# A change to a kernel

A Trainium2 kernel in Tile. Each change is traced through the code before it is run; then its result is given, and at the end why.

## The inputs

The reference program's inputs, by name, type and shape:

~~~text
x: float32 [4, 1024, 256]
ctx_1024: float32 [4, 77, 256]
_lenS2: int32 [4]
L0_attn_ln_w: float32 [256]
L0_attn_ln_b: float32 [256]
L0_attn_Wq: float32 [256, 256]
L0_attn_Wk: float32 [256, 256]
L0_attn_Wv: float32 [256, 512]
L0_attn_conv_q: float32 [256, 4]
L0_attn_conv_k: float32 [256, 4]
L0_attn_conv_v: float32 [512, 4]
L0_attn_Wb: float32 [256, 4]
L0_attn_Wa: float32 [256, 4]
L0_attn_A_log: float32 [4]
L0_attn_dt_bias: float32 [4]
L0_attn_Wg: float32 [256, 512]
L0_attn_norm_w: float32 [128]
L0_attn_Wo: float32 [512, 256]
L0_xattn_Wq: float32 [256, 1024]
L0_xattn_Wk: float32 [256, 1024]
L0_xattn_Wv: float32 [256, 1024]
L0_xattn_Wo: float32 [1024, 256]
L0_xattn_q_norm_w: float32 [64]
L0_xattn_k_norm_w: float32 [64]
L0_ffn_router_w: float32 [8, 256]
L0_ffn_gate_w: float32 [8, 256, 512]
L0_ffn_gate_b: float32 [8, 512]
L0_ffn_up_w: float32 [8, 256, 512]
L0_ffn_up_b: float32 [8, 512]
L0_ffn_down_w: float32 [8, 512, 256]
L0_ffn_down_b: float32 [8, 256]
~~~

## The kernel

This version passes the check below.

~~~python
from contextlib import ExitStack
import numpy as np
import concourse.bass as bass
import concourse.tile as tile
from concourse import mybir
from concourse._compat import with_exitstack
F32 = mybir.dt.float32
I32 = mybir.dt.int32
AF = mybir.ActivationFunctionType
ALU = mybir.AluOpType
AX = mybir.AxisListType
PSUM = bass.MemoryType.PSUM
P = 128
B, T, D = 4, 1024, 256
NS = T // P
KC = D // P
H, HK, HV = 4, 64, 128
DV = H * HV
NCH = (2 * D + DV) // P
NQK = 2 * D // P
KCONV = 4
HALO = KCONV - 1
XH, XD, SC = 16, 64, 77
XC = XH * XD // P
NE, FF = 8, 512
FC = FF // P
EPS = 1e-5
LEVELS = (2, 4, 8, 16, 32, 64)
C_LNW, C_LNB = 0, KC
C_CONV = 2 * KC
C_XQ = C_CONV + NCH * KCONV
C_XK = C_XQ + 1
C_GB = C_XK + 1
C_UB = C_GB + NE * FC
NCOLS = C_UB + NE * FC
R_ALOG, R_DT, R_NW = 0, H, 2 * H
NROWS = 2 * H + HV
K_ID, K_LE, K_GT, K_NGE, K_ONE, K_M1, K_M1T = range(7)
K_LEV = 7
NSQ = K_LEV + len(LEVELS)
N_POS, N_PART, N_HEAD = 0, SC, SC + 1
N_LT = N_HEAD + 2
NNARROW = N_LT + NE * NE
def _consts():
    k = np.arange(P)[:, None]
    c = np.arange(P)[None, :]
    def level(m):
        return (k // m == c // m + 1) & ((c // m) % 2 == 0)
    sq = np.zeros((NSQ, P, P), np.float32)
    sq[K_ID] = k == c
    sq[K_LE] = k <= c
    sq[K_GT] = k > c
    sq[K_NGE] = -1.0 * (c >= k)
    sq[K_ONE] = 1.0
    sq[K_M1] = level(1)
    sq[K_M1T] = level(1).T
    for n, m in enumerate(LEVELS):
        sq[K_LEV + n] = level(m)
    narrow = np.zeros((P, NNARROW), np.float32)
    narrow[:, N_POS : N_POS + SC] = np.arange(SC)
    narrow[:, N_PART] = np.arange(P)
    narrow[:, N_HEAD : N_HEAD + 2] = k // XD == np.arange(2)
    e = np.arange(NE)
    narrow[:, N_LT:] = (e[None, :] < e[:, None]).reshape(-1)
    return np.ascontiguousarray(sq.transpose(1, 0, 2)), narrow
@with_exitstack
def kernel_body(ctx: ExitStack, tc: tile.TileContext, a: dict, out: bass.AP, upto=3):
    nc = tc.nc
    mm = nc.tensor.matmul
    def bc(ap, shape):
        return ap.to_broadcast(shape)
    const = ctx.enter_context(tc.tile_pool(name="const", bufs=1))
    keep = ctx.enter_context(tc.tile_pool(name="keep", bufs=1))
    ps_pool = ctx.enter_context(tc.tile_pool(name="ps", bufs=8, space=PSUM))
    def bank(name):
        return ps_pool.tile([P, 512], F32, tag="bank", name=name)
    sq = const.tile([P, NSQ, P], F32, name="sq")
    nc.sync.dma_start(out=sq, in_=a["consts"])
    nw = const.tile([P, NNARROW], F32, name="nw")
    nc.sync.dma_start(out=nw, in_=a["narrow"])
    cols = const.tile([P, NCOLS], F32, name="cols")
    nc.sync.dma_start(out=cols, in_=a["cols"])
    rows = const.tile([P, NROWS], F32, name="rows")
    nc.sync.dma_start(out=rows, in_=a["rows"])
    ident, le, gt, nge, ones = (sq[:, n, :] for n in (K_ID, K_LE, K_GT, K_NGE, K_ONE))
    nhalf = const.tile([P, 64], F32, name="nhalf")
    nc.gpsimd.memset(nhalf, -0.5)
    xs = []
    for i in range(NS):
        xt = keep.tile([P, B, D], F32, tag=f"xs{i}", name=f"xs{i}")
        nc.sync.dma_start(out=xt, in_=a["x"][:, i * P : (i + 1) * P, :].rearrange("b p d -> p b d"))
        xs.append(xt)
    def rsqrt(pool, src, n, eps, scale, name):
        r = pool.tile([P, n], F32, tag=name, name=name, bufs=4)
        nc.vector.tensor_scalar(r, src, scale, eps, ALU.mult, ALU.add)
        nc.gpsimd.tensor_tensor(r, r, nhalf[:, :n], ALU.pow)
        return r
    def moments(pool, src, name):
        st = pool.tile([P, 6], F32, tag=f"st{name}", name=f"st{name}", bufs=4)
        mv = pool.tile([P, 2], F32, tag=f"mv{name}", name=f"mv{name}", bufs=4)
        nc.vector.bn_stats(st, src)
        nc.vector.bn_aggr(mv, st)
        return mv
    def layernorm(pool, dst, src, name):
        mv = moments(pool, src, name)
        r = rsqrt(pool, mv[:, 1:2], 1, EPS, 1.0, f"rs{name}")
        nc.vector.tensor_scalar(dst, src, mv[:, 0:1], r, ALU.subtract, ALU.mult)
    def dump():
        for i in range(NS):
            nc.sync.dma_start(
                out=out[:, i * P : (i + 1) * P, :].rearrange("b p d -> p b d"), in_=xs[i]
            )
    def interleave(*gens):
        gens = list(gens)
        while gens:
            for g in list(gens):
                if next(g, gens) is gens:
                    gens.remove(g)
    scan_scope, proj_scope = ExitStack(), ExitStack()
    wp = scan_scope.enter_context(tc.tile_pool(name="dw", bufs=1))
    wk = scan_scope.enter_context(tc.tile_pool(name="dwk", bufs=2))
    slab = scan_scope.enter_context(tc.tile_pool(name="dslab", bufs=2))
    pj = proj_scope.enter_context(tc.tile_pool(name="pj", bufs=1, side="right"))
    wqkv = pj.tile([P, KC, NCH * P], F32, name="wqkv")
    wba = pj.tile([P, KC, 2 * H], F32, name="wba")
    off = 0
    for name, n in (("L0_attn_Wq", D), ("L0_attn_Wk", D), ("L0_attn_Wv", DV)):
        nc.scalar.dma_start(
            out=wqkv[:, :, off : off + n], in_=a[name].rearrange("(c p) n -> p c n", p=P)
        )
        off += n
    nc.scalar.dma_start(out=wba, in_=a["wba"].rearrange("(c p) n -> p c n", p=P))
    wg = wp.tile([P, KC, DV], F32, name="wg")
    nc.scalar.dma_start(out=wg, in_=a["L0_attn_Wg"].rearrange("(c p) n -> p c n", p=P))
    wo = wp.tile([P, H, D], F32, name="wo")
    nc.scalar.dma_start(out=wo, in_=a["L0_attn_Wo"].rearrange("(h p) n -> p h n", p=P))
    nega = pj.tile([P, H], F32, name="nega")
    nc.scalar.activation(nega, rows[:, R_ALOG : R_ALOG + H], AF.Exp)
    nc.vector.tensor_scalar(nega, nega, 1e30, -1.0, ALU.min, ALU.mult)
    state = []
    for b in range(B):
        s = wp.tile([P, 2, 2 * HV], F32, tag=f"state{b}", name=f"state{b}")
        nc.gpsimd.memset(s, 0.0)
        state.append(s)
    halo = pj.tile([P, NCH, B, HALO], F32, name="halo")
    nc.gpsimd.memset(halo, 0.0)
    def project(i, made):
        nT = slab.tile([P, KC, B * P], F32, tag="nT", name="nT")
        nrm = []
        for b in range(B):
            n = pj.tile([P, D], F32, tag="nrm", name="nrm", bufs=4)
            layernorm(slab, n, xs[i][:, b, :], "a")
            nrm.append(n)
        for c in range(KC):
            pt = bank("pt")
            for b in range(B):
                nc.tensor.transpose(
                    pt[:, b * P : (b + 1) * P], nrm[b][:, c * P : (c + 1) * P], ident
                )
            yield
            nc.vector.tensor_scalar(
                nT[:, c, :],
                pt,
                cols[:, C_LNW + c : C_LNW + c + 1],
                cols[:, C_LNB + c : C_LNB + c + 1],
                ALU.mult,
                ALU.add,
            )
        pb = bank("pb")
        pba = pb[:, 0 : B * 2 * H].rearrange("p (b n) -> p b n", b=B)
        for b in range(B):
            for kc in range(KC):
                mm(
                    pba[:, b, :],
                    lhsT=nT[:, kc, b * P : (b + 1) * P],
                    rhs=wba[:, kc, :],
                    start=kc == 0,
                    stop=kc == KC - 1,
                )
        yield
        def small(name):
            return slab.tile([P, B, H], F32, tag=name, name=name)
        beta, za, u, s, s2, p, g = (small(n) for n in ("beta", "za", "u", "s", "s2", "p", "g"))
        nc.scalar.activation(beta, pba[:, :, 0:H], AF.Exp, scale=-1.0)
        nc.vector.tensor_tensor(
            za,
            pba[:, :, H : 2 * H],
            bc(rows[:, R_DT : R_DT + H].unsqueeze(1), [P, B, H]),
            ALU.add,
        )
        nc.vector.tensor_scalar_add(beta, beta, 1.0)
        nc.vector.reciprocal(beta, beta)
        nc.vector.scalar_tensor_tensor(u, za, -1.0, za, ALU.mult, ALU.max)
        nc.scalar.activation(u, u, AF.Exp, scale=-1.0)
        nc.vector.tensor_scalar_add(s, u, 2.0)
        nc.vector.reciprocal(s, s)
        nc.vector.tensor_tensor(s, s, u, ALU.mult)
        nc.vector.tensor_tensor(s2, s, s, ALU.mult)
        nc.vector.tensor_scalar_mul(p, s2, 1.0 / 17)
        for k in (15, 13, 11, 9, 7, 5, 3):
            nc.vector.scalar_tensor_tensor(p, p, 1.0 / k, s2, ALU.add, ALU.mult)
        nc.vector.scalar_tensor_tensor(p, p, 1.0, s, ALU.add, ALU.mult)
        nc.vector.tensor_scalar_max(za, za, 0.0)
        nc.vector.scalar_tensor_tensor(g, p, 2.0, za, ALU.mult, ALU.add)
        nc.vector.tensor_tensor(g, g, bc(nega.unsqueeze(1), [P, B, H]), ALU.mult)
        nc.vector.tensor_scalar_max(g, g, -1e30)
        pd = bank("pd")
        for n, m in enumerate((le, gt, ones)):
            mm(
                pd[:, n * B * H : (n + 1) * B * H],
                lhsT=m,
                rhs=g.rearrange("p b h -> p (b h)"),
                start=True,
                stop=True,
            )
        yield
        ex = slab.tile([P, 3, B, H], F32, tag="ex", name="ex")
        nc.scalar.activation(ex.rearrange("p n b h -> p (n b h)"), pd[:, 0 : 3 * B * H], AF.Exp)
        nb, cw, cd = (small(n) for n in ("nb", "cw", "cd"))
        nc.vector.tensor_scalar_mul(nb, beta, -1.0)
        nc.vector.tensor_scalar_mul(cw, ex[:, 0], -1.0)
        nc.vector.tensor_tensor(cd, ex[:, 1], beta, ALU.mult)
        el = slab.tile([P, B, 2], F32, tag="el", name="el")
        whole = ex[:, 2].rearrange("p b (r q) -> p b r q", q=2)
        for par in range(2):
            h0 = par * HK
            nc.vector.tensor_copy(el[h0 : h0 + HK], whole[h0 : h0 + HK, :, :, par])
        chans = []
        for c in range(NCH):
            pp = bank("pp")
            for kc in range(KC):
                mm(
                    pp,
                    lhsT=wqkv[:, kc, c * P : (c + 1) * P],
                    rhs=nT[:, kc, :],
                    start=kc == 0,
                    stop=kc == KC - 1,
                )
            yield
            pre = pj.tile([P, B, HALO + P], F32, tag="pre", name="pre", bufs=3)
            nc.gpsimd.tensor_copy(pre[:, :, 0:HALO], halo[:, c])
            nc.scalar.copy(pre[:, :, HALO:], pp.rearrange("p (b t) -> p b t", b=B))
            nc.gpsimd.tensor_copy(halo[:, c], pre[:, :, P : P + HALO])
            acc = pj.tile([P, B, P], F32, tag="acc", name="acc", bufs=2)
            w0 = C_CONV + c * KCONV
            nc.vector.tensor_scalar_mul(acc, pre[:, :, 0:P], cols[:, w0 : w0 + 1])
            for j in range(1, KCONV):
                nc.vector.scalar_tensor_tensor(
                    acc, pre[:, :, j : j + P], cols[:, w0 + j : w0 + j + 1], acc, ALU.mult, ALU.add
                )
            ch = pj.tile([P, B, P], F32, tag=f"ch{c}", name="ch")
            nc.scalar.activation(ch, acc, AF.Silu)
            chans.append(ch)
        made.update(nT=nT, chans=chans, g=g, ex=ex, nb=nb, cw=cw, cd=cd, el=el)
    def work(name, shape, **kw):
        return wk.tile(shape, F32, tag=name, name=name, **kw)
    def scale(dst, src, by, n):
        nc.gpsimd.tensor_tensor(dst, src, bc(by.unsqueeze(2), [P, H, n]), ALU.mult)
    def prepare(b, made, t):
        g, ex, chans = made["g"], made["ex"], made["chans"]
        pt = bank("ptok")
        for c in range(NQK):
            nc.tensor.transpose(pt[:, c * P : (c + 1) * P], chans[c][:, b, :], ident)
        gm = work("gm", [P, H, P], bufs=1)
        nc.gpsimd.tensor_tensor(
            gm, bc(le.unsqueeze(1), [P, H, P]), bc(g[:, b, :].unsqueeze(2), [P, H, P]), ALU.mult
        )
        yield
        pt3 = pt.rearrange("p (h d) -> p h d", d=HK)
        sqr = work("sqr", [P, 2 * H, HK])
        nc.scalar.activation(sqr, pt3, AF.Square)
        ss = slab.tile([P, 2 * H], F32, tag="ss", name="ss", bufs=4)
        nc.vector.tensor_reduce(ss, sqr, AX.X, ALU.add)
        rr = rsqrt(slab, ss, 2 * H, 1e-6, 1.0, "rr")
        nc.gpsimd.tensor_scalar_mul(rr[:, 0:H], rr[:, 0:H], HK**-0.5)
        pe = bank("pe")
        mm(pe, lhsT=gt, rhs=gm.rearrange("p h t -> p (h t)"), start=True, stop=True)
        ee = work("ee", [P, H, 2, P])
        nc.scalar.activation(ee[:, :, 0, :], pe.rearrange("p (h t) -> p h t", h=H), AF.Exp)
        scale(ee[:, :, 0, :], ee[:, :, 0, :], made["nb"][:, b, :], P)
        nc.gpsimd.tensor_tensor(
            ee[:, :, 1, :], ee[:, :, 0, :], bc(nge.unsqueeze(1), [P, H, P]), ALU.mult
        )
        yield
        qk = work("qk", [P, 2 * H, HK])
        nc.vector.tensor_tensor(qk, pt3, bc(rr.unsqueeze(2), [P, 2 * H, HK]), ALU.mult)
        t["kw"], t["kd"] = work("kw", [P, H, HK], bufs=4), work("kd", [P, H, HK], bufs=4)
        qd = work("qd", [P, H, HK])
        scale(qd, qk[:, :H], ex[:, 0, b, :], HK)
        scale(t["kw"], qk[:, H:], made["cw"][:, b, :], HK)
        scale(t["kd"], qk[:, H:], made["cd"][:, b, :], HK)
        pv = bank("pv")
        for c in range(H):
            nc.tensor.transpose(pv[:, c * P : (c + 1) * P], chans[NQK + c][:, b, :], ident)
        yield
        t["vt"] = work("vt", [P, H, HV], bufs=4)
        nc.scalar.copy(t["vt"].rearrange("p h v -> p (h v)"), pv)
        pq = bank("pq")
        for r in range(2):
            for n, h0 in enumerate((H, 0)):
                nc.tensor.transpose(
                    pq[:, (2 * r + n) * P : (2 * r + n + 1) * P],
                    qk[:, h0 + 2 * r : h0 + 2 * r + 2, :].rearrange("p h d -> p (h d)"),
                    ident,
                )
        yield
        kqT = work("kqT", [P, 2, 2, P])
        nc.scalar.copy(kqT.rearrange("p r n t -> p (r n t)"), pq)
        pqd = bank("pqd")
        for r in range(2):
            nc.tensor.transpose(
                pqd[:, r * P : (r + 1) * P],
                qd[:, 2 * r : 2 * r + 2, :].rearrange("p h d -> p (h d)"),
                ident,
            )
        yield
        t["qdT"] = work("qdT", [P, 2, P], bufs=4)
        nc.scalar.copy(t["qdT"].rearrange("p r t -> p (r t)"), pqd[:, 0 : 2 * P])
        t["bp"] = bp = work("bp", [P, H, 2, P], bufs=4)
        for par in range(2):
            h0 = par * HK
            pk = bank("pk")
            for r in range(2):
                mm(
                    pk[:, r * 2 * P : (r + 1) * 2 * P],
                    lhsT=kqT[h0 : h0 + HK, r, 0, :],
                    rhs=kqT[h0 : h0 + HK, r, :, :].rearrange("p n t -> p (n t)"),
                    start=True,
                    stop=True,
                )
            yield
            nc.vector.tensor_tensor(
                bp.rearrange("p (r q) n t -> p r q (n t)", q=2)[:, :, par, :],
                pk.rearrange("p (r x) -> p r x", r=2),
                ee.rearrange("p (r q) n t -> p r q (n t)", q=2)[:, :, par, :],
                ALU.mult,
            )
    def invert(t):
        bp = t["bp"]
        pw = bank("pw")
        for h in range(H):
            nc.tensor.transpose(pw[:, h * P : (h + 1) * P], bp[:, h, 0, :], ident)
        tr = work("tr", [P, H, P], bufs=4)
        t["tt"] = tt = work("tt", [P, H, P], bufs=4)
        ib = bc(ident.unsqueeze(1), [P, H, P])
        m1, m1t = (bc(sq[:, n, :].unsqueeze(1), [P, H, P]) for n in (K_M1, K_M1T))
        nc.gpsimd.tensor_tensor(tt, bp[:, :, 0, :], m1t, ALU.mult)
        nc.gpsimd.tensor_tensor(tt, tt, ib, ALU.add)
        yield
        nc.vector.tensor_tensor(tr, pw.rearrange("p (h t) -> p h t", h=H), m1, ALU.mult)
        nc.vector.tensor_tensor(tr, tr, ib, ALU.add)
        for n, m in enumerate(LEVELS):
            def half(x, k, m=m):
                return x.rearrange("p h (j k m) -> p h j k m", k=2, m=m)[:, :, :, k, :]
            pl = bank("pl")
            for h in range(H):
                mm(
                    pl[:, h * HK : (h + 1) * HK],
                    lhsT=bp[:, h, 0, :],
                    rhs=half(tr, 0)[:, h],
                    start=True,
                    stop=True,
                )
            p1 = work("p1", [P, H, P], bufs=4)
            nc.gpsimd.memset(half(p1, 1), 0.0)
            yield
            mask = half(sq[:, K_LEV + n : K_LEV + n + 1, :], 0)
            nc.vector.tensor_tensor(
                half(p1, 0),
                pl[:, 0 : H * HK].rearrange("p (h j m) -> p h j m", h=H, m=m),
                bc(mask, [P, H, HK // m, m]),
                ALU.mult,
            )
            pu = bank("pu")
            for h in range(H):
                if m < P // 2:
                    mm(
                        pu[:, h * HK : (h + 1) * HK],
                        lhsT=tt[:, h, :],
                        rhs=half(p1, 0)[:, h],
                        start=True,
                        stop=True,
                    )
                mm(
                    pu[:, (H + h) * HK : (H + h + 1) * HK],
                    lhsT=p1[:, h, :],
                    rhs=half(tt, 1)[:, h],
                    start=True,
                    stop=True,
                )
            yield
            for k, x in ((0, tr), (1, tt)):
                if k == 1 or m < P // 2:
                    nc.vector.tensor_tensor(
                        half(x, k),
                        half(x, k),
                        pu[:, k * H * HK : (k + 1) * H * HK].rearrange(
                            "p (h j m) -> p h j m", h=H, m=m
                        ),
                        ALU.add,
                    )
    def scan(i, b, made, t):
        tt, bp, nT = t["tt"], t["bp"], made["nT"]
        pwt = bank("pwt")
        for h in range(H):
            h0 = (h % 2) * HK
            mm(
                pwt[h0 : h0 + HK, (h // 2) * P : (h // 2 + 1) * P],
                lhsT=t["kw"][:, h, :],
                rhs=tt[:, h, :],
                start=True,
                stop=True,
            )
        yield
        wt = work("wt", [P, 2, P])
        nc.scalar.copy(wt.rearrange("p r t -> p (r t)"), pwt[:, 0 : 2 * P])
        py = bank("py")
        for h in range(H):
            mm(
                py[:, h * HV : (h + 1) * HV],
                lhsT=tt[:, h, :],
                rhs=t["vt"][:, h, :],
                start=h == 0,
                stop=False,
            )
        for r in range(2):
            mm(
                py[:, r * 2 * HV : (r + 1) * 2 * HV],
                lhsT=wt[:, r, :],
                rhs=state[b][:, r, :],
                start=False,
                stop=r == 1,
            )
        yield
        y = work("p1", [P, H, HV], bufs=4)
        nc.vector.tensor_copy(y.rearrange("p h v -> p (h v)"), py)
        po = bank("po")
        for r in range(2):
            mm(
                po[:, r * 2 * HV : (r + 1) * 2 * HV],
                lhsT=t["qdT"][:, r, :],
                rhs=state[b][:, r, :],
                start=r == 0,
                stop=False,
            )
        for h in range(H):
            mm(
                po[:, h * HV : (h + 1) * HV],
                lhsT=bp[:, h, 1, :],
                rhs=y[:, h, :],
                start=False,
                stop=h == H - 1,
            )
        pst = bank("pst")
        for h in range(H):
            h0 = (h % 2) * HK
            mm(
                pst[h0 : h0 + HK, (h // 2) * HV : (h // 2 + 1) * HV],
                lhsT=t["kd"][:, h, :],
                rhs=y[:, h, :],
                start=True,
                stop=True,
            )
        for h in range(H):
            r, q = h // 2, h % 2
            s = state[b][q * HK : (q + 1) * HK, r, q * HV : (q + 1) * HV]
            nc.vector.scalar_tensor_tensor(
                s,
                s,
                made["el"][q * HK : (q + 1) * HK, b, r : r + 1],
                pst[q * HK : (q + 1) * HK, r * HV : (r + 1) * HV],
                ALU.mult,
                ALU.add,
            )
        yield
        po3 = po.rearrange("p (h v) -> p h v", h=H)
        osq = work("sqr", [P, H, HV])
        nc.scalar.activation(osq, po3, AF.Square)
        so = slab.tile([P, H], F32, tag="so", name="so", bufs=4)
        nc.vector.tensor_reduce(so, osq, AX.X, ALU.add)
        ro = rsqrt(slab, so, H, EPS, 1.0 / HV, "ro")
        yield
        pg = bank("pg")
        for kc in range(KC):
            mm(
                pg,
                lhsT=nT[:, kc, b * P : (b + 1) * P],
                rhs=wg[:, kc, :],
                start=kc == 0,
                stop=kc == KC - 1,
            )
        sg = work("sg", [P, H, HV])
        nc.scalar.activation(sg, pg.rearrange("p (h v) -> p h v", h=H), AF.Silu)
        nc.gpsimd.tensor_tensor(
            sg, sg, bc(rows[:, R_NW : R_NW + HV].unsqueeze(1), [P, H, HV]), ALU.mult
        )
        og = work("tr", [P, H, HV], bufs=4)
        nc.vector.tensor_tensor(og, po3, bc(ro.unsqueeze(2), [P, H, HV]), ALU.mult)
        nc.gpsimd.tensor_tensor(og, og, sg, ALU.mult)
        yield
        pot = bank("pot")
        for h in range(H):
            nc.tensor.transpose(pot[:, h * P : (h + 1) * P], og[:, h, :], ident)
        yield
        ot = work("tt", [P, H, P], bufs=4)
        nc.scalar.copy(ot.rearrange("p h t -> p (h t)"), pot)
        px = bank("px")
        for h in range(H):
            mm(px[:, 0:D], lhsT=ot[:, h, :], rhs=wo[:, h, :], start=h == 0, stop=h == H - 1)
        yield
        x1 = work("x1", [P, D])
        nc.vector.scalar_tensor_tensor(x1, xs[i][:, b, :], 2.0, px[:, 0:D], ALU.mult, ALU.add)
        layernorm(slab, xs[i][:, b, :], x1, "b")
    made = [{} for _ in range(NS)]
    interleave(project(0, made[0]))
    for i in range(NS):
        t = [{} for _ in range(B)]
        for b in range(0, B, 2):
            interleave(prepare(b, made[i], t[b]), prepare(b + 1, made[i], t[b + 1]))
        ahead = [project(i + 1, made[i + 1])] if i + 1 < NS else []
        interleave(*ahead, *(invert(t[b]) for b in range(B)))
        interleave(*(scan(i, b, made[i], t[b]) for b in range(B)))
        if i + 2 == NS:
            proj_scope.close()
            xw_scope, xkv_scope = ExitStack(), ExitStack()
            xw = xw_scope.enter_context(tc.tile_pool(name="xw", bufs=1, side="right"))
            xkv = xkv_scope.enter_context(tc.tile_pool(name="xkv", bufs=1, side="right"))
            xwq = xw.tile([P, KC, XH * XD], F32, name="xwq")
            xwo = xw.tile([P, XC, D], F32, name="xwo")
            xwk = xkv.tile([P, KC, XH * XD], F32, name="xwk")
            xwv = xkv.tile([P, KC, XH * XD], F32, name="xwv")
            for w, n in ((xwk, "Wk"), (xwv, "Wv"), (xwq, "Wq"), (xwo, "Wo")):
                nc.sync.dma_start(
                    out=w, in_=a[f"L0_xattn_{n}"].rearrange("(c p) n -> p c n", p=P)
                )
    scan_scope.close()
    if upto == 1:
        xw_scope.close(), xkv_scope.close()
        return dump()
    ew = ctx.enter_context(tc.tile_pool(name="ew", bufs=2))
    def expert_weights(e):
        gw = ew.tile([P, KC, FF], F32, tag="gw", name="gw")
        uw = ew.tile([P, KC, FF], F32, tag="uw", name="uw")
        dw = ew.tile([P, FC, D], F32, tag="dw", name="dw")
        for w, n in ((gw, "gate_w"), (uw, "up_w"), (dw, "down_w")):
            nc.sync.dma_start(out=w, in_=a[f"L0_ffn_{n}"][e].rearrange("(c p) n -> p c n", p=P))
        return gw, uw, dw
    weights = {}
    x_scope = ExitStack()
    xk = x_scope.enter_context(tc.tile_pool(name="xk", bufs=1))
    xp = x_scope.enter_context(tc.tile_pool(name="xp", bufs=2))
    kbd = xk.tile([P, XC, B, 2 * SC], F32, name="kbd")
    nc.gpsimd.memset(kbd, 0.0)
    vs = xk.tile([SC, B, XH * XD], F32, name="vs")
    ctx_scope = ExitStack()
    cp = ctx_scope.enter_context(tc.tile_pool(name="cp", bufs=2))
    cx = cp.tile([SC, B, D], F32, name="cx", bufs=1)
    nc.sync.dma_start(out=cx, in_=a["ctx_1024"].rearrange("b s d -> s b d"))
    leni = cp.tile([P, B], I32, name="leni", bufs=1)
    nc.sync.dma_start(out=leni, in_=a["lens"])
    for e in range(2):
        weights[e] = expert_weights(e)
    lens = xk.tile([P, B], F32, name="lens")
    nc.vector.tensor_copy(lens, leni)
    alive = xk.tile([SC, B], F32, name="alive")
    nc.vector.tensor_scalar(alive, lens[:SC], nw[:SC, N_PART : N_PART + 1], None, ALU.is_gt)
    bias = xk.tile([P, B, SC], F32, name="bias")
    for b in range(B):
        nc.vector.tensor_scalar(
            bias[:, b, :], nw[:, N_POS : N_POS + SC], lens[:, b : b + 1], -1e9, ALU.is_ge, ALU.mult
        )
    wqk = xk.tile([P, 1], F32, name="wqk")
    nc.vector.tensor_tensor(wqk, cols[:, C_XQ : C_XQ + 1], cols[:, C_XK : C_XK + 1], ALU.mult)
    cT = cp.tile([P, KC, B * SC], F32, name="cT", bufs=1)
    for c in range(KC):
        pt = bank("pc")
        for b in range(B):
            nc.tensor.transpose(
                pt[:, b * SC : (b + 1) * SC], cx[:, b, c * P : (c + 1) * P], ident[:SC, :SC]
            )
        nc.vector.tensor_copy(cT[:, c, :], pt[:, 0 : B * SC])
    def context(b):
        def projected(w, j):
            ps = bank("pkv")
            for kc in range(KC):
                mm(
                    ps[:SC, :],
                    lhsT=cT[:, kc, b * SC : (b + 1) * SC],
                    rhs=w[:, kc, j * 512 : (j + 1) * 512],
                    start=kc == 0,
                    stop=kc == KC - 1,
                )
            return ps[:SC, :]
        for j in range(2):
            pv = projected(xwv, j)
            yield
            nc.scalar.copy(vs[:, b, j * 512 : (j + 1) * 512], pv)
        for j in range(2):
            pk = projected(xwk, j)
            yield
            pk3 = pk.rearrange("p (h d) -> p h d", d=XD)
            ksq = cp.tile([SC, XH // 2, XD], F32, tag="ksq", name="ksq")
            nc.scalar.activation(ksq, pk3, AF.Square)
            ks = cp.tile([SC, XH // 2], F32, tag="ks", name="ks")
            nc.vector.tensor_reduce(ks, ksq, AX.X, ALU.add)
            kr = cp.tile([SC, XH // 2], F32, tag="kr", name="kr")
            nc.vector.tensor_scalar(kr, ks, 1.0 / XD, EPS, ALU.mult, ALU.add)
            nc.gpsimd.tensor_tensor(kr, kr, nhalf[:SC, : XH // 2], ALU.pow)
            nc.gpsimd.tensor_scalar_mul(kr, kr, alive[:, b : b + 1])
            kn = cp.tile([SC, XH // 2, XD], F32, tag="kn", name="kn", bufs=4)
            nc.vector.tensor_tensor(kn, pk3, bc(kr.unsqueeze(2), [SC, XH // 2, XD]), ALU.mult)
            yield
            pt = bank("pkt")
            for c in range(4):
                nc.tensor.transpose(
                    pt[:, c * SC : (c + 1) * SC],
                    kn[:, 2 * c : 2 * c + 2, :].rearrange("p h d -> p (h d)"),
                    ident[:SC, :SC],
                )
            yield
            for q in range(2):
                r = slice(q * XD, (q + 1) * XD)
                nc.vector.tensor_scalar_mul(
                    kbd[r, 4 * j : 4 * j + 4, b, q * SC : (q + 1) * SC],
                    pt[r, 0 : 4 * SC].rearrange("p (c s) -> p c s", s=SC),
                    wqk[r],
                )
    interleave(*(context(b) for b in range(B)))
    ctx_scope.close()
    xkv_scope.close()
    xq = x_scope.enter_context(tc.tile_pool(name="xq", bufs=2))
    def queries(i, t):
        xT = xp.tile([P, KC, B * P], F32, tag="xT", name="xT", bufs=1)
        for c in range(KC):
            pt = bank("pxt")
            for b in range(B):
                nc.tensor.transpose(
                    pt[:, b * P : (b + 1) * P], xs[i][:, b, c * P : (c + 1) * P], ident
                )
            yield
            nc.scalar.copy(xT[:, c, :], pt)
        t["qT"] = qT = xq.tile([P, XC, B * P], F32, tag="qT", name="qT")
        pss = bank("pss")
        for c in range(XC):
            pp = bank("pq")
            for kc in range(KC):
                mm(
                    pp,
                    lhsT=xwq[:, kc, c * P : (c + 1) * P],
                    rhs=xT[:, kc, :],
                    start=kc == 0,
                    stop=kc == KC - 1,
                )
            yield
            nc.scalar.copy(qT[:, c, :], pp)
            qsq = xp.tile([P, B * P], F32, tag="qsq", name="qsq")
            nc.scalar.activation(qsq, pp, AF.Square)
            yield
            for b in range(B):
                mm(
                    pss[:, b * XH + 2 * c : b * XH + 2 * c + 2],
                    lhsT=qsq[:, b * P : (b + 1) * P],
                    rhs=nw[:, N_HEAD : N_HEAD + 2],
                    start=True,
                    stop=True,
                )
        ss = xp.tile([P, B, XH], F32, tag="qss", name="qss")
        nc.vector.tensor_copy(ss.rearrange("p b h -> p (b h)"), pss[:, 0 : B * XH])
        t["ss"] = ss
    def attend(i, b, t):
        rq = rsqrt(xp, t["ss"][:, b, :], XH, XD * EPS, 1.0, "rq")
        sc = xq.tile([P, XH, SC], F32, tag="sc", name="sc", bufs=4)
        for c0, n in ((0, 3), (3, 3), (6, 2)):
            ps = bank("psc")
            for c in range(c0, c0 + n):
                mm(
                    ps[:, (c - c0) * 2 * SC : (c - c0 + 1) * 2 * SC],
                    lhsT=t["qT"][:, c, b * P : (b + 1) * P],
                    rhs=kbd[:, c, b, :],
                    start=True,
                    stop=True,
                )
            yield
            nc.vector.tensor_tensor(
                sc[:, 2 * c0 : 2 * (c0 + n), :],
                ps[:, 0 : n * 2 * SC].rearrange("p (h s) -> p h s", s=SC),
                bc(rq[:, 2 * c0 : 2 * (c0 + n)].unsqueeze(2), [P, 2 * n, SC]),
                ALU.mult,
            )
        nc.gpsimd.tensor_tensor(sc, sc, bc(bias[:, b : b + 1, :], [P, XH, SC]), ALU.add)
        yield
        top = xp.tile([P, XH], F32, tag="top", name="top", bufs=4)
        nc.vector.tensor_reduce(top, sc, AX.X, ALU.max)
        nc.vector.tensor_tensor(sc, sc, bc(top.unsqueeze(2), [P, XH, SC]), ALU.subtract)
        nc.scalar.activation(sc, sc, AF.Exp)
        yield
        den = xp.tile([P, XH], F32, tag="den", name="den", bufs=4)
        nc.vector.tensor_reduce(den, sc, AX.X, ALU.add)
        nc.vector.reciprocal(den, den)
        nc.gpsimd.tensor_tensor(sc, sc, bc(den.unsqueeze(2), [P, XH, SC]), ALU.mult)
        yield
        oT = xp.tile([P, XC, P], F32, tag="oT", name="oT", bufs=4)
        for g in range(4):
            pt = bank("pat")
            for h in range(4):
                nc.tensor.transpose(pt[:SC, h * P : (h + 1) * P], sc[:, 4 * g + h, :], ident)
            yield
            aT = xp.tile([SC, 4, P], F32, tag="aT", name="aT", bufs=3)
            if g % 2:
                nc.scalar.copy(aT.rearrange("p h t -> p (h t)"), pt[:SC, :])
            else:
                nc.vector.tensor_copy(aT.rearrange("p h t -> p (h t)"), pt[:SC, :])
            po = bank("pav")
            for h in range(4):
                r = slice((h % 2) * XD, (h % 2 + 1) * XD)
                mm(
                    po[r, (h // 2) * P : (h // 2 + 1) * P],
                    lhsT=vs[:, b, (4 * g + h) * XD : (4 * g + h + 1) * XD],
                    rhs=aT[:, h, :],
                    start=True,
                    stop=True,
                )
            yield
            nc.scalar.copy(oT[:, 2 * g : 2 * g + 2, :].rearrange("p c t -> p (c t)"), po[:, 0 : 2 * P])
        px = bank("pxo")
        for c in range(XC):
            mm(px[:, 0:D], lhsT=oT[:, c, :], rhs=xwo[:, c, :], start=c == 0, stop=c == XC - 1)
        yield
        x2 = xp.tile([P, D], F32, tag="x2", name="x2")
        nc.vector.tensor_tensor(x2, xs[i][:, b, :], px[:, 0:D], ALU.add)
        layernorm(xp, xs[i][:, b, :], x2, "c")
    t = [{} for _ in range(NS)]
    interleave(queries(0, t[0]))
    for i in range(NS):
        ahead = [queries(i + 1, t[i + 1])] if i + 1 < NS else []
        interleave(*ahead, *(attend(i, b, t[i]) for b in range(B)))
    x_scope.close()
    xw_scope.close()
    if upto == 2:
        return dump()
    ek = ctx.enter_context(tc.tile_pool(name="ek", bufs=1))
    ep = ctx.enter_context(tc.tile_pool(name="ep", bufs=2))
    rw = ek.tile([P, KC, NE], F32, name="rw")
    nc.scalar.dma_start(out=rw, in_=a["rwT"].rearrange("(c p) e -> p c e", p=P))
    db = ek.tile([NE, D], F32, name="db")
    nc.scalar.dma_start(out=db, in_=a["L0_ffn_down_b"])
    xTs, pws = [], []
    def route(i):
        xT = ek.tile([P, KC, B * P], F32, tag=f"xT{i}", name="xT3")
        for c in range(KC):
            pt = bank("pet")
            for b in range(B):
                nc.tensor.transpose(
                    pt[:, b * P : (b + 1) * P], xs[i][:, b, c * P : (c + 1) * P], ident
                )
            nc.scalar.copy(xT[:, c, :], pt)
        xTs.append(xT)
        pr = bank("pr")
        lg = pr[:, 0 : B * NE].rearrange("p (b e) -> p b e", b=B)
        for b in range(B):
            for c in range(KC):
                mm(
                    lg[:, b, :],
                    lhsT=xT[:, c, b * P : (b + 1) * P],
                    rhs=rw[:, c, :],
                    start=c == 0,
                    stop=c == KC - 1,
                )
        pw = ek.tile([P, B, NE], F32, tag=f"pw{i}", name="pw")
        red = ep.tile([P, B], F32, tag="red", name="red")
        def over(x):
            return bc(x.unsqueeze(2), [P, B, NE])
        nc.vector.tensor_reduce(red, lg, AX.X, ALU.max)
        nc.vector.tensor_tensor(pw, lg, over(red), ALU.subtract)
        nc.scalar.activation(pw, pw, AF.Exp)
        nc.vector.tensor_reduce(red, pw, AX.X, ALU.add)
        nc.vector.reciprocal(red, red)
        nc.vector.tensor_tensor(pw, pw, over(red), ALU.mult)
        big, same = (ep.tile([P, B, NE, NE], F32, tag=n, name=n) for n in ("big", "same"))
        pj_, pe_ = bc(pw.unsqueeze(2), [P, B, NE, NE]), bc(pw.unsqueeze(3), [P, B, NE, NE])
        lt = nw[:, N_LT : N_LT + NE * NE].rearrange("p (o e j) -> p o e j", o=1, e=NE)
        nc.vector.tensor_tensor(big, pj_, pe_, ALU.is_gt)
        nc.vector.tensor_tensor(same, pj_, pe_, ALU.is_equal)
        nc.vector.tensor_tensor(same, same, bc(lt, [P, B, NE, NE]), ALU.mult)
        nc.vector.tensor_tensor(big, big, same, ALU.add)
        rank = ep.tile([P, B, NE], F32, tag="rank", name="rank")
        nc.vector.tensor_reduce(rank, big, AX.X, ALU.add)
        nc.vector.scalar_tensor_tensor(pw, rank, 1.5, pw, ALU.is_lt, ALU.mult)
        nc.vector.tensor_reduce(red, pw, AX.X, ALU.add)
        nc.vector.tensor_scalar_add(red, red, 1e-9)
        nc.vector.reciprocal(red, red)
        nc.vector.tensor_tensor(pw, pw, over(red), ALU.mult)
        pws.append(pw)
    def output_bias(i):
        pt = bank("ppt")
        for b in range(B):
            mm(
                pt[:NE, b * P : (b + 1) * P],
                lhsT=pws[i][:, b, :],
                rhs=ident,
                start=True,
                stop=True,
            )
        pT = ep.tile([NE, B * P], F32, tag="pT", name="pT")
        nc.scalar.copy(pT, pt[:NE, :])
        for r in range(B // 2):
            px = bank("pdb")
            for j in range(2):
                b = 2 * r + j
                mm(
                    px[:, j * D : (j + 1) * D],
                    lhsT=pT[:, b * P : (b + 1) * P],
                    rhs=db,
                    start=True,
                    stop=True,
                )
            x = xs[i][:, 2 * r : 2 * r + 2, :]
            nc.vector.tensor_tensor(x, x, px.rearrange("p (b d) -> p b d", b=2), ALU.add)
    def hidden(e, i):
        gw, uw, _ = weights[e]
        hT = ep.tile([P, FC, B * P], F32, tag="hT", name="hT")
        for f in range(FC):
            pg, pu = bank("pgt"), bank("pup")
            for ps, w in ((pg, gw), (pu, uw)):
                for c in range(KC):
                    mm(
                        ps,
                        lhsT=w[:, c, f * P : (f + 1) * P],
                        rhs=xTs[i][:, c, :],
                        start=c == 0,
                        stop=c == KC - 1,
                    )
            k = e * FC + f
            sg = ep.tile([P, B * P], F32, tag="sg", name="sge", bufs=3)
            nc.scalar.activation(sg, pg, AF.Silu, bias=cols[:, C_GB + k : C_GB + k + 1])
            nc.vector.scalar_tensor_tensor(
                hT[:, f, :], pu, cols[:, C_UB + k : C_UB + k + 1], sg, ALU.add, ALU.mult
            )
        return hT
    def down(e, i, hT):
        dw = weights[e][2]
        for b in range(B):
            px = bank("pdn")
            for f in range(FC):
                mm(
                    px[:, 0:D],
                    lhsT=hT[:, f, b * P : (b + 1) * P],
                    rhs=dw[:, f, :],
                    start=f == 0,
                    stop=f == FC - 1,
                )
            x = xs[i][:, b, :]
            nc.vector.scalar_tensor_tensor(
                x, px[:, 0:D], pws[i][:, b, e : e + 1], x, ALU.mult, ALU.add
            )
        if e == NE - 1:
            y = ep.tile([P, B, D], F32, tag="y", name="yo")
            for b in range(B):
                layernorm(ep, y[:, b, :], xs[i][:, b, :], "d")
            nc.sync.dma_start(
                out=out[:, i * P : (i + 1) * P, :].rearrange("b p d -> p b d"), in_=y
            )
    last = None
    for e in range(NE):
        if e >= 2:
            weights[e] = expert_weights(e)
        for i in range(NS):
            if e == 0:
                route(i)
            hT = hidden(e, i)
            if e == 0:
                output_bias(i)
            if last:
                down(*last)
            last = (e, i, hT)
    down(*last)
_WHOLE = [
    "x",
    "ctx_1024",
    "L0_attn_Wq",
    "L0_attn_Wk",
    "L0_attn_Wv",
    "L0_attn_Wg",
    "L0_attn_Wo",
    "L0_xattn_Wq",
    "L0_xattn_Wk",
    "L0_xattn_Wv",
    "L0_xattn_Wo",
    "L0_ffn_gate_w",
    "L0_ffn_up_w",
    "L0_ffn_down_w",
    "L0_ffn_down_b",
]
def _laid_out(inputs):
    g = {k: np.asarray(v) for k, v in inputs.items()}
    def columns(v, n):
        return np.asarray(v).reshape(n, P).T
    conv = np.concatenate([g[f"L0_attn_conv_{n}"] for n in "qkv"], axis=0)
    cols = np.concatenate(
        [
            columns(g["L0_attn_ln_w"], KC),
            columns(g["L0_attn_ln_b"], KC),
            conv.reshape(NCH, P, KCONV).transpose(1, 0, 2).reshape(P, NCH * KCONV),
            np.tile(g["L0_xattn_q_norm_w"], P // XD).reshape(P, 1),
            np.tile(g["L0_xattn_k_norm_w"], P // XD).reshape(P, 1),
            columns(g["L0_ffn_gate_b"], NE * FC),
            columns(g["L0_ffn_up_b"], NE * FC),
        ],
        axis=1,
    )
    row = np.concatenate([g["L0_attn_A_log"], g["L0_attn_dt_bias"], g["L0_attn_norm_w"]])
    arrays = {k: g[k] for k in _WHOLE}
    arrays["cols"] = cols
    arrays["rows"] = np.tile(row[None, :], (P, 1))
    arrays["lens"] = np.tile(g["_lenS2"][None, :], (P, 1))
    arrays["wba"] = np.concatenate([g["L0_attn_Wb"], g["L0_attn_Wa"]], axis=1)
    arrays["rwT"] = g["L0_ffn_router_w"].T
    arrays["consts"], arrays["narrow"] = _consts()
    return {f"in_{k}": np.ascontiguousarray(v) for k, v in arrays.items()}
def kernel(**inputs):
    import concourse.bacc as _bacc
    from concourse.bass_utils import run_bass_kernel_spmd as _run
    nc = _bacc.Bacc("TRN2", target_bir_lowering=False, num_devices=1)
    arrays = _laid_out(inputs)
    args = {
        k[3:]: nc.dram_tensor(k, v.shape, mybir.dt.from_np(v.dtype), kind="ExternalInput").ap()
        for k, v in arrays.items()
    }
    out = nc.dram_tensor("out_0", (B, T, D), F32, kind="ExternalOutput").ap()
    with tile.TileContext(nc) as tc:
        kernel_body(tc, args, out)
    r = _run(nc, [arrays], core_ids=[0])
    return r.results[0]["out_0"]
~~~

## The check

Each version is built for the chip and then run in the instruction-level simulator with its race detector on. The run must end, and the outputs must be finite and agree with the reference within bounds. A version can fail by a data race, a semaphore race, a deadlock, NaN or inf, wrong values, a read of memory that it has not written, or a refusal by the build. The simulator fills memory that was never written with NaN and refuses most reads of bytes that still belong to an earlier tile. Tile gives a tile its slot at its first write; tiles of one tag take their slots in the order in which the code first writes them, while other ready work may be reordered; a deadlock over slots is found when the kernel is built.

## Change 1, to the kernel above

~~~diff
--- before.py
+++ after.py
@@ -83,7 +83,7 @@
     rows = const.tile([P, NROWS], F32, name="rows")
     nc.sync.dma_start(out=rows, in_=a["rows"])
     ident, le, gt, nge, ones = (sq[:, n, :] for n in (K_ID, K_LE, K_GT, K_NGE, K_ONE))
-    nhalf = const.tile([P, 64], F32, name="nhalf")
+    nhalf = const.tile([P, XH], F32, name="nhalf")
     nc.gpsimd.memset(nhalf, -0.5)
     xs = []
     for i in range(NS):
@@ -119,7 +119,7 @@
     scan_scope, proj_scope = ExitStack(), ExitStack()
     wp = scan_scope.enter_context(tc.tile_pool(name="dw", bufs=1))
     wk = scan_scope.enter_context(tc.tile_pool(name="dwk", bufs=2))
-    slab = scan_scope.enter_context(tc.tile_pool(name="dslab", bufs=2))
+    slab = scan_scope.enter_context(tc.tile_pool(name="dslab", bufs=3))
     pj = proj_scope.enter_context(tc.tile_pool(name="pj", bufs=1, side="right"))
     wqkv = pj.tile([P, KC, NCH * P], F32, name="wqkv")
     wba = pj.tile([P, KC, 2 * H], F32, name="wba")
@@ -237,19 +237,18 @@
                     stop=kc == KC - 1,
                 )
             yield
-            pre = pj.tile([P, B, HALO + P], F32, tag="pre", name="pre", bufs=3)
+            pre = pj.tile([P, B, HALO + P], F32, tag="pre", name="pre", bufs=2)
             nc.gpsimd.tensor_copy(pre[:, :, 0:HALO], halo[:, c])
             nc.scalar.copy(pre[:, :, HALO:], pp.rearrange("p (b t) -> p b t", b=B))
             nc.gpsimd.tensor_copy(halo[:, c], pre[:, :, P : P + HALO])
-            acc = pj.tile([P, B, P], F32, tag="acc", name="acc", bufs=2)
+            ch = pj.tile([P, B, P], F32, tag=f"ch{c}", name="ch", bufs=2)
             w0 = C_CONV + c * KCONV
-            nc.vector.tensor_scalar_mul(acc, pre[:, :, 0:P], cols[:, w0 : w0 + 1])
+            nc.vector.tensor_scalar_mul(ch, pre[:, :, 0:P], cols[:, w0 : w0 + 1])
             for j in range(1, KCONV):
                 nc.vector.scalar_tensor_tensor(
-                    acc, pre[:, :, j : j + P], cols[:, w0 + j : w0 + j + 1], acc, ALU.mult, ALU.add
-                )
-            ch = pj.tile([P, B, P], F32, tag=f"ch{c}", name="ch")
-            nc.scalar.activation(ch, acc, AF.Silu)
+                    ch, pre[:, :, j : j + P], cols[:, w0 + j : w0 + j + 1], ch, ALU.mult, ALU.add
+                )
+            nc.scalar.activation(ch, ch, AF.Silu)
             chans.append(ch)
         made.update(nT=nT, chans=chans, g=g, ex=ex, nb=nb, cw=cw, cd=cd, el=el)
     def work(name, shape, **kw):
@@ -261,21 +260,20 @@
         pt = bank("ptok")
         for c in range(NQK):
             nc.tensor.transpose(pt[:, c * P : (c + 1) * P], chans[c][:, b, :], ident)
-        gm = work("gm", [P, H, P], bufs=1)
+        ee = work("ee", [P, H, 2, P])
         nc.gpsimd.tensor_tensor(
-            gm, bc(le.unsqueeze(1), [P, H, P]), bc(g[:, b, :].unsqueeze(2), [P, H, P]), ALU.mult
+            ee[:, :, 1, :], bc(le.unsqueeze(1), [P, H, P]), bc(g[:, b, :].unsqueeze(2), [P, H, P]), ALU.mult
         )
         yield
         pt3 = pt.rearrange("p (h d) -> p h d", d=HK)
-        sqr = work("sqr", [P, 2 * H, HK])
+        sqr = work("sqr", [P, 2 * H, HK], bufs=3)
         nc.scalar.activation(sqr, pt3, AF.Square)
         ss = slab.tile([P, 2 * H], F32, tag="ss", name="ss", bufs=4)
         nc.vector.tensor_reduce(ss, sqr, AX.X, ALU.add)
         rr = rsqrt(slab, ss, 2 * H, 1e-6, 1.0, "rr")
         nc.gpsimd.tensor_scalar_mul(rr[:, 0:H], rr[:, 0:H], HK**-0.5)
         pe = bank("pe")
-        mm(pe, lhsT=gt, rhs=gm.rearrange("p h t -> p (h t)"), start=True, stop=True)
-        ee = work("ee", [P, H, 2, P])
+        mm(pe, lhsT=gt, rhs=ee[:, :, 1, :], start=True, stop=True)
         nc.scalar.activation(ee[:, :, 0, :], pe.rearrange("p (h t) -> p h t", h=H), AF.Exp)
         scale(ee[:, :, 0, :], ee[:, :, 0, :], made["nb"][:, b, :], P)
         nc.gpsimd.tensor_tensor(
@@ -285,7 +283,7 @@
         qk = work("qk", [P, 2 * H, HK])
         nc.vector.tensor_tensor(qk, pt3, bc(rr.unsqueeze(2), [P, 2 * H, HK]), ALU.mult)
         t["kw"], t["kd"] = work("kw", [P, H, HK], bufs=4), work("kd", [P, H, HK], bufs=4)
-        qd = work("qd", [P, H, HK])
+        qd = work("qd", [P, H, HK], bufs=3)
         scale(qd, qk[:, :H], ex[:, 0, b, :], HK)
         scale(t["kw"], qk[:, H:], made["cw"][:, b, :], HK)
         scale(t["kd"], qk[:, H:], made["cd"][:, b, :], HK)
@@ -412,7 +410,7 @@
                 stop=True,
             )
         yield
-        wt = work("wt", [P, 2, P])
+        wt = work("qd", [P, 2, P], bufs=3)
         nc.scalar.copy(wt.rearrange("p r t -> p (r t)"), pwt[:, 0 : 2 * P])
         py = bank("py")
         for h in range(H):
@@ -474,7 +472,7 @@
             )
         yield
         po3 = po.rearrange("p (h v) -> p h v", h=H)
-        osq = work("sqr", [P, H, HV])
+        osq = work("sqr", [P, H, HV], bufs=3)
         nc.scalar.activation(osq, po3, AF.Square)
         so = slab.tile([P, H], F32, tag="so", name="so", bufs=4)
         nc.vector.tensor_reduce(so, osq, AX.X, ALU.add)
@@ -489,7 +487,7 @@
                 start=kc == 0,
                 stop=kc == KC - 1,
             )
-        sg = work("sg", [P, H, HV])
+        sg = work("sqr", [P, H, HV], bufs=3)
         nc.scalar.activation(sg, pg.rearrange("p (h v) -> p h v", h=H), AF.Silu)
         nc.gpsimd.tensor_tensor(
             sg, sg, bc(rows[:, R_NW : R_NW + HV].unsqueeze(1), [P, H, HV]), ALU.mult
@@ -508,34 +506,45 @@
         for h in range(H):
             mm(px[:, 0:D], lhsT=ot[:, h, :], rhs=wo[:, h, :], start=h == 0, stop=h == H - 1)
         yield
-        x1 = work("x1", [P, D])
+        x1 = work("qd", [P, D], bufs=3)
         nc.vector.scalar_tensor_tensor(x1, xs[i][:, b, :], 2.0, px[:, 0:D], ALU.mult, ALU.add)
         layernorm(slab, xs[i][:, b, :], x1, "b")
     made = [{} for _ in range(NS)]
+    parts = [[{} for _ in range(B)] for _ in range(NS)]
+    def ready(i, b):
+        while "chans" not in made[i]:
+            yield
+        yield from prepare(b, made[i], parts[i][b])
+    def turn(i, b):
+        if i >= 0:
+            yield from scan(i, b, made[i], parts[i][b])
+        if i + 1 < NS:
+            yield from ready(i + 1, b)
     interleave(project(0, made[0]))
+    interleave(*(ready(0, b) for b in (0, 1)))
     for i in range(NS):
-        t = [{} for _ in range(B)]
-        for b in range(0, B, 2):
-            interleave(prepare(b, made[i], t[b]), prepare(b + 1, made[i], t[b + 1]))
         ahead = [project(i + 1, made[i + 1])] if i + 1 < NS else []
-        interleave(*ahead, *(invert(t[b]) for b in range(B)))
-        interleave(*(scan(i, b, made[i], t[b]) for b in range(B)))
-        if i + 2 == NS:
-            proj_scope.close()
-            xw_scope, xkv_scope = ExitStack(), ExitStack()
-            xw = xw_scope.enter_context(tc.tile_pool(name="xw", bufs=1, side="right"))
-            xkv = xkv_scope.enter_context(tc.tile_pool(name="xkv", bufs=1, side="right"))
-            xwq = xw.tile([P, KC, XH * XD], F32, name="xwq")
-            xwo = xw.tile([P, XC, D], F32, name="xwo")
-            xwk = xkv.tile([P, KC, XH * XD], F32, name="xwk")
-            xwv = xkv.tile([P, KC, XH * XD], F32, name="xwv")
-            for w, n in ((xwk, "Wk"), (xwv, "Wv"), (xwq, "Wq"), (xwo, "Wo")):
-                nc.sync.dma_start(
-                    out=w, in_=a[f"L0_xattn_{n}"].rearrange("(c p) n -> p c n", p=P)
-                )
+        interleave(*(invert(parts[i][b]) for b in (0, 1)), *(turn(i - 1, b) for b in (2, 3)), *ahead)
+        if i + 1 == NS:
+            break
+        interleave(*(invert(parts[i][b]) for b in (2, 3)), *(turn(i, b) for b in (0, 1)))
+    proj_scope.close()
+    xw_scope, xkv_scope = ExitStack(), ExitStack()
+    xw = xw_scope.enter_context(tc.tile_pool(name="xw", bufs=1, side="right"))
+    xkv = xkv_scope.enter_context(tc.tile_pool(name="xkv", bufs=1, side="right"))
+    xwq = xw.tile([P, KC, XH * XD], F32, name="xwq")
+    xwo = xw.tile([P, XC, D], F32, name="xwo")
+    xwk = xkv.tile([P, KC, XH * XD], F32, name="xwk")
+    xwv = xkv.tile([P, KC, XH * XD], F32, name="xwv")
+    for w, n in ((xwk, "Wk"), (xwv, "Wv"), (xwq, "Wq"), (xwo, "Wo")):
+        nc.sync.dma_start(
+            out=w, in_=a[f"L0_xattn_{n}"].rearrange("(c p) n -> p c n", p=P)
+        )
+    interleave(*(invert(parts[i][b]) for b in (2, 3)), *(turn(i, b) for b in (0, 1)))
+    interleave(*(turn(i, b) for b in (2, 3)))
     scan_scope.close()
     if upto == 1:
-        xw_scope.close(), xkv_scope.close()
+        xkv_scope.close(), xw_scope.close()
         return dump()
     ew = ctx.enter_context(tc.tile_pool(name="ew", bufs=2))
     def expert_weights(e):
~~~

### Trace

1. Hunks in order.
 - `nhalf`: 64 columns become XH = 16.
 - `slab`: default `bufs` 2 becomes 3 (`nT`, ten smalls, `ex`, `el`).
 - `project`: `pre` 3 slots to 2; `acc` gone; `ch{c}` 1 slot to 2, with convolution and Silu in place.
 - `prepare`: `gm` gone, its product written to `ee[:, :, 1, :]`; `sqr` and `qd` get 3 slots.
 - `scan`: `wt` and `x1` move to tag `qd`; `sg` moves to `sqr`.
 - Driver: `parts`, `ready`, `turn`; two pairs of b staggered; `proj_scope` closed after the loop; the `xw`/`xkv` close order swapped for `upto == 1`.

2. `nhalf`: is any power wider than 16? `rsqrt` is called with n = 1, 2*H = 8, H = 4 and XH = 16; `context` uses `nhalf[:SC, : XH // 2]`, 8 columns. Sixteen suffices.

3. Driver, first trips. `project(0)` runs to its end and sets `made[0]`. `ready(0, 0)` and `ready(0, 1)` find "chans" and run `prepare`. At i = 0 stage A holds invert(0,0), invert(0,1), turn(-1,2), turn(-1,3), project(1). `turn(-1, b)` skips scan and prepares (0,2) and (0,3). Stage B inverts (0,2) and (0,3) while `turn(0, 0)` and `turn(0, 1)` scan, then prepare (1,0) and (1,1); `made[1]` was filled when stage A drained, so `ready` never spins.
 Middle, i = 3: A inverts (3,0),(3,1), scans (2,2),(2,3), prepares (3,2),(3,3), projects 4. Every "tt" and "bp" read was set in an earlier interleave.
 Last, i = 7: A scans (6,2),(6,3) and prepares (7,2),(7,3); `ahead` is empty; break. Then i is still 7: invert (7,2),(7,3) with scans (7,0),(7,1), then scans (7,2),(7,3). `if i + 1 < NS` prevents a prepare of step 8. Each scan runs once, and for each b in increasing i, so `state[b]` is updated in order.

4. Does `proj_scope.close()` cut off a reader? The `pj` tiles are `wqkv`, `wba`, `nega`, `halo`, `nrm`, `pre` and `ch`. The last `chans` reader is prepare(7,3), before the close. Scan and invert use `wp`, `wk` and `slab` only. The `xw` DMAs into the freed area depend on tile releases, which Tile tracks. Nothing is cut.

5. `slab` depth. During A(i), scan(i-1, 2..3) reads `nT` and `el` of i-1, prepare(i, ..) reads `g`, `ex`, `nb`, `cw`, `cd` of i, and project(i+1) writes new ones. That is three generations. The set of i-2 had its last reader in A(i-1). Three slots are exactly enough.

6. `ch{c}`, two slots. In A(i), prepare(i,2) reads `ch` of i and project(i+1) writes the other. Generation i-1 ended with prepare(i-1,3) in A(i-1). `pre` is written and fully read between two yields, so one tile is live. In place, `nc.scalar.activation(ch, ch, AF.Silu)` has equal shapes and follows the convolution by tile dependencies.

7. Could the slots of `tt` lock? At the start of A(i) the two inverts take `tt` in their first segment while (i-1,2) and (i-1,3) hold theirs until `py`: four of four. Scan's `ot` takes one in a later segment, after its own `tt` had its last read at `py`; it is read by `px` before the yield. Peak four. Stage B mirrors this with (i,0),(i,1) held. No wait closes a circle.

8. `tr`: two from invert plus two `og`, each alive across one yield: four of four; older ones ended with the previous stage. `p1`: two inverts hold one each, and `y` is written and consumed in one segment: three of four.

9. `kw`, `kd`, `vt`, `qdT`, `bp`, four each: in A(i), (i,0),(i,1) and (i-1,2),(i-1,3) are held. A turn prepares only after its scan finishes, and both turns advance in step; the scan's reads of all five end by its third segment. So each new tile finds a freed slot.

10. `sqr`, 3 slots: prepare's square, `osq` and `sg` are each written and read between yields; one live in code order. `qd`, 3 slots: prepare's `qd` is held across yields, two at once; `wt` and `x1` end inside their segment, and lockstep keeps scan apart from prepare. `bufs=3` is given at every use of both tags. `ee` has two slots for two prepares, the earlier pair being finished.

11. PSUM banks, 8. Across a yield, invert holds 1, a scan or prepare 1, project 1: 2 + 2 + 1 = 5. Inside a segment a turn may hold 2 (`pt` with `pe`, `po` with `pst` or `pg`), making 6. This fits.

12. `ee` as scratch: gpsimd writes `ee[:, :, 1, :]`, the matmul reads it as `rhs`, Exp fills `ee[:, :, 0, :]`, then gpsimd overwrites half 1 with the `nge` product. Read before overwrite is a dependency on one tile, which Tile orders. Is the operand legal? It is [P, 4, 128] with row step 256, against `pe` [P, 512]; 512 columns, one bank. The kept `rhs=half(tr, 0)[:, h]` likewise feeds a stepped 3-D operand to a flat output, so the builder takes the form; the Trainium skill's PSUM page only calls non-contiguous access slow for matmuls.

13. Space, bytes per partition, rounded to 32.
 const: 6656 + 576 + 416 + 544 + 64 = 8256. keep: 32768. wp: 4096 + 4096 + 8192 = 16384.
 wk: ee 8192, sqr 6144, qk 4096, kw and kd 8192, qd 3072, vt 8192, kqT 4096, qdT 4096, bp 16384, tr, tt and p1 24576: 87040.
 slab: nT 12288, smalls 1920, ex 576, el 96, statistics about 1280: 16160.
 pj: 8192 + 64 + 32 + 384 + 4096 + 4224 + 32768 = 49760.
 Sum 210368. The Trainium skill's SBUF page gives 224 KiB less 16 KiB scratch, 212992. It fits by about 2,500 bytes. Afterwards `xw` and `xkv` take 32768 in place of 49760.

14. The swapped close is LIFO (`xkv` was opened last) and sits on the untaken `upto == 1` path.

15. Weighing: no fault is found. The riskiest points are the `tt` slots, closed by `ot` coming after the last read at `py`, and the tight space, closed by the byte sum. The strided `rhs=ee[:, :, 1, :]` is ordered by tile dependencies. The forecast is that the version passes.

Verdict before the run: it passes the check (chance of passing: 89 in 100).

### Result

The version passed the check.

## Why change 1 passed

A near version deadlocked:

~~~text
DeadlockException: Deadlock detected!
Tile pre_1949 (needed by I-1950, InstTensorCopy from kernel.py::241) is waiting for a slot of tag 'pre' (without tag= or offset=, a tile's tag is its name) of pool 'pj' (bufs=2); all of that tag's slots are held by pre_1835, pre_1883.
Tile nT_1539 (needed by I-1617, InstTensorScalarPtr from kernel.py::161) is waiting for a slot of tag 'nT' (without tag= or offset=, a tile's tag is its name) of pool 'dslab' (bufs=2); all of that tag's slots are held by nT_125, nT_484.
[cut]
~~~

From that version to this one (the hunks that bear on the fault; 4 others are left out):

~~~diff
--- before.py
+++ after.py
@@ -120,5 +120,5 @@
     wp = scan_scope.enter_context(tc.tile_pool(name="dw", bufs=1))
     wk = scan_scope.enter_context(tc.tile_pool(name="dwk", bufs=2))
-    slab = scan_scope.enter_context(tc.tile_pool(name="dslab", bufs=2))
+    slab = scan_scope.enter_context(tc.tile_pool(name="dslab", bufs=3))
     pj = proj_scope.enter_context(tc.tile_pool(name="pj", bufs=1, side="right"))
     wqkv = pj.tile([P, KC, NCH * P], F32, name="wqkv")
~~~

The deciding place is tag `nT`. At i = 1, stage A puts `project(2)` beside `turn(0, 2)` and `turn(0, 3)`, whose scans still read the `nT` of step 0 at `pg`. Step 1's `nT` is live as well, so `project(2)` makes a third generation. `bufs=3` on `dslab` gives it a free slot. The `nT` of step i-2 has its last reader in stage A(i-1), one loop trip earlier, so three are enough.

The near version had `bufs=2`. Its message says `nT_1539` waits while `nT_125` and `nT_484` hold both slots; these match steps 2, 0 and 1. The cycle is likely closed through tag `bank`. `project(2)` reaches `pb` in its third segment, and the matmul that first writes `pb` needs the new `nT`. The scans reach `pg` only in their fifth. Banks are first written in code order, so `pg` cannot precede `pb`, and `nT_125` is never released.

The `pre` line is likely a consequence. The GpSimd halo copy takes a slot without waiting for `pp`, and `pp` needs the missing `nT`. `pre` has two slots in the passing version too.

The rule, slots by first write and in code order within a tag, is the stated Tile behaviour; the holders come from the message. In the starting kernel all scans of step i preceded `project(i + 2)`, so two slots served.

On a chip. No chip run of this version is shown, and a pass in the simulator leaves that open.

The trace in hindsight. Step 5 decided it: three generations of `nT` counted against three slots, the very count the near version lacked. It did not work out how two slots would lock through `pb` and `pg`.

Step 6 is false where it says of `pre` "so one tile is live": the near version's message shows two held, `pre_1835` and `pre_1883`, because the halo copy's first write does not wait for `pp`. Step 8's count of three for `p1` has the same flaw: its first write is a GpSimd memset that waits for no matmul, so a later level's `p1` can take a slot early, and three is a count in code order and not a bound. Step 4's "only" is too strong, since scan and invert also read `const` tiles and scan reads `xs`; its conclusion stands, because neither reads `pj`.

The byte sum recounts to 210368, leaving about 2,500. The result settles step 12's doubt about the stepped `rhs=ee[:, :, 1, :]` for the build and the simulator only, and step 7's doubt about the four `tt` slots. No step rested on left-out lines.

To carry over. When stages of different loop steps are overlapped in Tile, count for each shared tag how many steps' tiles have a reader still to come at the new tile's first write, and check whether those readers need slots of another tag that come later in code order.
